# A change to a kernel

A Trainium2 kernel in raw Bass. Each change is traced through the code before it is run; then its result is given, and at the end why.

## The inputs

From the reference program:

~~~python
kernel_name = 'mk_conv_preact_d4_conv_nchw32_r4_824ed0'
~~~

The reference program's inputs, by name, type and shape:

~~~text
x: float32 [16, 32, 64, 64]
L0_conv_weights_r: float32 [4, 32, 32, 8, 16]
L0_conv_weights_i: float32 [4, 32, 32, 8, 16]
L1_conv_gain: float32 [1, 6]
L2_conv_weight: float32 [32, 32, 5, 5]
L3_conv_weights: float32 [32, 32, 64, 64]
~~~

## The kernel

This version passes the check below. Parts that the changes do not touch are left out, as marked.

~~~python
from contextlib import ExitStack
import numpy as np
import concourse.bass as bass
from concourse import mybir
F32 = mybir.dt.float32
F16 = mybir.dt.float16
I32 = mybir.dt.int32
ALU = mybir.AluOpType
ACT = mybir.ActivationFunctionType
AX = mybir.AxisListType
B, C, N = 16, 32, 64
P = 128
Q = B * C // P
IB = P // C
PIX = N * N
CH = 512
NCH = PIX // CH
ROWS = CH // N
SLOT = N // 2
KT = 16
K2 = 8
BAND = 50
L0_BLOCKS = [list(range(0, N - BAND - K2)), list(range(BAND, N - K2)), list(range(N - K2, N)),
             list(range(N - BAND - K2, N - BAND))]
L0_OFF = [0, 6, 12, 20]
KX = sum(len(b) for b in L0_BLOCKS)
SLOT_AT = [[8 * (f // 2) + 2 * k + f % 2 for k in range(4)] for f in range(SLOT // 4)]
PS = 8
NB = 6
KS = 5
# ... lines 31 to 34 left out
START = 32
# ... lines 36 to 47 left out
    kx = np.array(sum(L0_BLOCKS, []))
# ... lines 49 to 67 left out
    for half in range(2):
# ... lines 69 to 85 left out
    ky = np.minimum(y, PS - y).astype(np.float32)
# ... lines 87 to 110 left out
        high = out[k].astype(np.float16)
# ... lines 112 to 123 left out
class Program:
    def __init__(self, nc, ctx, ins, out):
        self.nc, self.ins, self.out, self.names = nc, ins, out, set()
        self.ctx = ctx
        self.X = self.sb(ctx, "X", [P, Q, PIX])
        self.ident = self.sb(ctx, "ident", [P, P])
        self.pair = self.sb(ctx, "pair", [P, P])
# ... lines 131 to 139 left out
        self.banks = ctx.enter_context(nc.psum_tensor("bank", [P, 8, CH], F32))
        self.psum = [self.banks[:, i] for i in range(8)]
        self.zero = self.sb(ctx, "zero", [P, 1])
        self.pace = self.sem("pace")
        self.kf = nc.dram_tensor("kf", (SLOT // 4, 2, P, C // IB, IB * N), F32, kind="Internal").ap()
        self.kf_stored = [self.sem(f"kf_stored{p}") for p in range(2)]
        self.xf = nc.dram_tensor("xf", (Q, 2, C, KT, KX * 2 * IB), F32, kind="Internal").ap()
    def sb(self, ctx, name, shape, dt=F32):
        return ctx.enter_context(self.nc.sbuf_tensor(name, shape, dt))
    def sem(self, name):
        assert name not in self.names
        self.names.add(name)
        return self.ctx.enter_context(self.nc.semaphore(name))
    def keep_warm(self, pe, n):
        for _ in range(n):
# ... lines 155 to 159 left out
        at = (NCH + 2) * q
# ... lines 161 to 168 left out
    def stats_stage(self, name, loads=(), copies=()):
        summed, read, deviation, done = (self.sem(f"{name}_{x}") for x in ("sum", "var", "dev", "norm"))
        gm, sm = self.gm, self.psum[0]
        const = self.sem(f"{name}_const")
        with self.nc.Block() as block:
            @block.sync
            def _(sp):
                for t, n in loads:
                    sp.dma_start(t[:], self.ins[n]).then_inc(const, 16)
                for to, of in copies:
                    sp.dma_start(to, of).then_inc(const, 16)
                if loads or copies:
                    sp.wait_ge(const, 16 * (len(loads) + len(copies)))
            @block.tensor
            def _(pe):
                pe.matmul(sm[:, 0:2 * Q], self.pair[:], self.st[:].rearrange("p q t -> p (q t)"),
                          start=True, stop=True).then_inc(summed, 1)
            @block.scalar
            def _(act):
                act.wait_ge(read, 4)
                act.activation(self.sd[:], self.var[:], ACT.Sqrt, bias=self.eps[:, 0:1]).then_inc(deviation, 1)
            @block.vector
            def _(dve):
                dve.wait_ge(summed, 1)
                dve.tensor_copy(gm[:].rearrange("p q t -> p (q t)"), sm[:, 0:2 * Q]).then_inc(read, 1)
                dve.wait_ge(read, 1)
                dve.tensor_tensor(self.var[:], gm[:, :, 0], gm[:, :, 0], ALU.mult).then_inc(read, 1)
                dve.wait_ge(read, 2)
                dve.tensor_tensor(self.var[:], gm[:, :, 1], self.var[:], ALU.subtract).then_inc(read, 1)
                dve.wait_ge(read, 3)
                dve.tensor_scalar(self.var[:], self.var[:], 0.0, None, ALU.max).then_inc(read, 1)
                dve.wait_ge(deviation, 1)
                dve.reciprocal(self.rstd[:], self.sd[:]).then_inc(done, 1)
                dve.wait_ge(done, 1)
                dve.scalar_tensor_tensor(self.shift[:], gm[:, :, 0], -1.0, self.rstd[:], ALU.mult, ALU.mult)
    def normalise(self, act, dst, q, c, ready, patches=False):
        to, of = dst[:, c * CH:(c + 1) * CH], self.X[:, q, c * CH:(c + 1) * CH]
        if patches:
            to = to.rearrange("p (a y x) -> p a y x", a=PS, x=PS)
            of = of.rearrange("p (y a x) -> p a y x", y=PS, x=PS)
        act.activation(to, of, ACT.Identity,
                       scale=self.rstd[:, bass.ds(q, 1)], bias=self.shift[:, bass.ds(q, 1)]).then_inc(ready, 1)
def kernel_spectra_stage(pr, loads, filt):
    nc, ps = pr.nc, pr.psum
    tiles = C // IB
# ... lines 214 to 227 stand in the diff
            @block.sync
            def _(sp):
                sp.dma_start(fw[:], pr.ins["ks_fw"]).then_inc(first, 16)
                def load(n, p):
                    for g in range(2):
                        at = slice(g * PIX // 2, (g + 1) * PIX // 2)
                        sp.dma_start(src[p][:].rearrange("p c m x -> p (c m x)")[:, at],
                                     pr.ins["L3_conv_weights"][n][:, at]).then_inc(loaded[p][g], 16)
                load(0, 0)
                for t, n in ((fh, "ks_fh"), (fh0, "ks_fh0"), (pr.ident, "ident"), (pr.pair, "pair")):
                    sp.dma_start(t[:], pr.ins[n]).then_inc(const, 16)
                load(1, 1)
                with sp.Fori(0, Q - 1) as i:
                    sp.dma_start(pr.X[:, i, :], x_groups[i]).then_inc(x_loaded, 16)
                    for p in range(2):
                        sp.wait_ge(turned, START + 8 * i + 4 * p + 4)
# ... lines 244 to 250 left out
            def _(pe):
                def transform_rows(n, p, m, nth):
                    for g in range(2):
                        if m == 0:
                            pe.wait_ge(loaded[p][g], 16 * nth + 16)
                        pe.wait_ge(rows_read, START + 8 * n + 4 * m + 2 * g - 2)
                        for c in range(C // 4):
                            for r in range(2):
                                at = slice(r * N, (r + 1) * N)
                                last = pe.matmul(ps[2 * g + r][:, c * N:(c + 1) * N], src[p][at, C // 4 * g + c, m], fw[at],
                                                 start=True, stop=True)
                        last.then_inc(turned, 1)
                def transform_columns(n, p, u):
                    if u == 0:
# ... lines 265 to 282 stand in the diff
                    for u in (0, 1):
                        transform_columns(n - 1, 1 - p, u)
                    transform_rows(n, p, 1, nth)
                    for u in (2, 3):
                        transform_columns(n - 1, 1 - p, u)
                pe.sem_inc(turned, START)
                pe.sem_inc(made, START)
# ... lines 290 to 293 left out
                with pe.Fori(0, tiles // 2 - 1) as i:
# ... lines 295 to 298 left out
                    transform_columns(tiles - 1, 1, u)
            @block.vector
            def _(dve):
# ... lines 302 to 307 stand in the diff
                        n = 2 * i + p
                        for m in range(2):
                            if p == 1:
# ... lines 311 to 313 left out
                                    pr.chunk_stats(dve, i, c, step)
                            if m == 0:
                                dve.wait_ge(made, START + 4 * n - 4)
# ... lines 317 to 324 stand in the diff
            @block.scalar
            def _(act):
                act.sem_inc(made_read, START)
                for p in range(2):
                    act.sem_inc(stored[p], START)
                with act.Fori(0, tiles // 2) as i:
                    for p in range(2):
                        n = 2 * i + p
                        act.wait_ge(stored[p], START + 32 * i)
                        for u in range(4):
                            act.wait_ge(made, START + 4 * n + u + 1)
# ... lines 336 to 339 left out
                        act.wait_ge(made_read, START + 4 * n + 4)
                        for part in range(2):
                            act.dma_start(pr.kf[:, part, :, n, :].rearrange("s p n -> p s n"),
                                          spec[p][:, :, part].rearrange("p s o k -> p s (o k)")).then_inc(stored[p], 16)
class Forward:
    AHEAD = 3
    RING = 4
    def __init__(self, pr, ctx, name, mats, slot_at, rows_by_act, normal_by):
        self.pr, self.slot_at = pr, slot_at
        self.S = len(slot_at)
        self.RW = 2 * 2 * 4 * self.S
        self.fw, self.fh, self.fh0 = mats
# ... lines 352 to 355 left out
        self.at = {u: n for n, u in enumerate(self.units)}
        self.rows_by = ["act" if j in rows_by_act else "dve" for j in range(NCH)]
        self.normal_by = normal_by
        self.turned, self.turned_read, self.high, self.made, self.kept = (
            pr.sem(f"{name}_{n}") for n in ("turned", "turned_read", "high", "made", "kept"))
        self.ready = {e: pr.sem(f"{name}_ready_{e}") for e in ("act", "dve", "pool")}
        self.rows_read = {e: pr.sem(f"{name}_rows_read_{e}") for e in ("act", "dve")}
        self.src = pr.sb(ctx, f"{name}_src", [P, self.RING, CH])
        self.th, self.tl = (pr.sb(ctx, f"{name}_{n}", [P, self.RING, CH], F16) for n in ("th", "tl"))
        self.rows = [pr.sb(ctx, f"{name}_rows{p}", [P, N, 2, 4 * self.S]) for p in range(2)]
    def normal_count(self, e, q, j):
        return sum(self.normal_by(*divmod(m, NCH)) == e for m in range(NCH * q + j + 1))
# ... lines 368 to 384 left out
        ps, width = self.pr.psum, self.fh.shape[-1]
        def product(to, h, l, m):
            pe.matmul(to, h, m[:, 0], start=True, stop=False)
            pe.matmul(to, h, m[:, 1], start=False, stop=False)
            return pe.matmul(to, l, m[:, 0], start=False, stop=True)
# ... lines 390 to 425 left out
        turned = 0
# ... lines 427 to 441 left out
        pr = self.pr
# ... lines 443 to 445 left out
        to, of = self.src[:, (NCH * q + j) % self.RING], pr.X[:, q, j * CH:(j + 1) * CH]
        scale, shift = pr.rstd[:, q:q + 1], pr.shift[:, q:q + 1]
# ... lines 448 to 453 left out
        ps, units = self.pr.psum, self.units
# ... lines 455 to 480 left out
        ps, units = self.pr.psum, self.units
# ... lines 482 to 501 left out
def l0_forward_stage(pr, filt, mats, xb, wb, w_loaded, xb_loaded, y):
    nc, ps = pr.nc, pr.psum
    negated, moved = pr.sem("f0_negated"), [pr.sem(f"f0_moved{g}") for g in range(2)]
    S = KT // 4
    with ExitStack() as ctx:
        def normal_by(q, j):
            return "dve" if j in ((0, 1) if q == 0 else (2,)) else "act" if j in ((2,) if q == 0 else (6,)) else "pool"
        fwd = Forward(pr, ctx, "f0", mats, [[S * k + s for k in range(4)] for s in range(S)], (1, 5), normal_by)
        size = 2 * S * KX * 2 * IB
        xm = [y.rearrange("p t x r b -> p (t x r b)")[:, g * size:(g + 1) * size].rearrange(
            "p (t s x r b) -> p t s x r b", t=2, s=S, x=KX, r=2) for g in range(2)]
        with nc.Block() as block:
            @block.sync
            def _(sp):
                for p in range(2):
                    sp.wait_ge(pr.kf_stored[p], START + 16 * (C // IB))
                for w in range(4):
                    for part, n in enumerate(("L0_conv_weights_r", "L0_conv_weights_i")):
                        to = (w % 2 * 2 + part) * C
                        sp.dma_start(wb[to:to + C, w // 2].rearrange("p o x y -> p (o x y)"),
# ... lines 522 to 560 stand in the diff
                    made = bank[:, 0:IB * 2 * KX].rearrange("p (b k r) -> p k r b", b=IB, r=2)
# ... lines 562 to 573 stand in the diff
                    fwd.normalise(pool, "pool", 0, j)
                for kind, q, i in fwd.units:
                    if kind == 0:
                        fwd.normalise(pool, "pool", *divmod(NCH * q + i + fwd.RING, NCH))
                    else:
                        pool.wait_ge(fwd.kept, S * q + i + 1)
# ... lines 580 to 585 stand in the diff
    used = [len(b) for b in L0_BLOCKS]
    PAIR = 4 * K2
    seq = pr.sem("m0_seq")
    with ExitStack() as ctx:
        scaled = pr.sb(ctx, "c2_scaled", [P, C, KS * KS])
        parts = [pr.sb(ctx, f"c2_part{i}", [P, C, KS * KS], F16) for i in range(2)]
        with nc.Block() as block:
# ... lines 593 to 599 stand in the diff
                            m = PAIR * t + (n + PAIR // 2 * (w % 2)) % PAIR
                            kt, x = m // K2, m % K2
                            if x >= used[w]:
                                continue
                            at = slice(w % 2 * 2 * C, (w % 2 + 1) * 2 * C)
                            last = pe.matmul(ps[m // 16][w * C:(w + 1) * C, m % 16 * 2 * B:(m % 16 + 1) * 2 * B],
                                             wb[at, w // 2, :, x, kt],
                                             xb[at, w // 2, :, kt, x].rearrange("p q r b -> p r q b"),
                                             start=True, stop=True)
                    last.then_inc(mixed, 1)
            def copy_out(copy, t, bank):
                for kt in (2 * bank, 2 * bank + 1):
                    for w in range(4):
                        copy(y[kt % 4 * C:(kt % 4 + 1) * C, t, L0_OFF[w]:L0_OFF[w] + used[w]].rearrange(
                            "p x r b -> p (x r b)"),
# ... lines 615 to 621 stand in the diff
                    dve.wait_ge(mixed, t + 1)
# ... lines 623 to 628 stand in the diff
                    act.wait_ge(mixed, t + 1)
                    copy_out(act.copy, t, 2 * t + 1)
            @block.gpsimd
            def _(pool):
                for p in range(2):
                    pool.wait_ge(pr.kf_stored[p], START + 16 * (C // IB))
                pool.memset(y[:, :, KX:].rearrange("p s x r b -> p s (x r b)"), 0.0)
def l0_inverse_stage(pr, y, mats, loads, copies):
    nc, ps = pr.nc, pr.psum
    HALVES = KT // 8
    G = N // 16
    turned, turned_read, made, made_read = (pr.sem(f"i0_{n}") for n in (
        "turned", "turned_read", "made", "made_read"))
    turned2, turned2_read, pixels, added, step, next_const = (pr.sem(f"i0_{n}") for n in (
        "turned2", "turned2_read", "pixels", "added", "step", "next_const"))
    mh, mw = mats
    with ExitStack() as ctx:
        cols = pr.sb(ctx, "i0_cols", [P, HALVES, 4, IB, C])
        rows = pr.sb(ctx, "i0_rows", [P, N, KT, 2])
# ... lines 648 to 650 left out
            def _(sp):
                for t, n in loads:
                    sp.dma_start(t[:], pr.ins[n]).then_inc(next_const, 16)
                for to, of in copies:
                    sp.dma_start(to, of).then_inc(next_const, 16)
                sp.wait_ge(next_const, 16 * (len(loads) + len(copies)))
# ... lines 657 to 714 left out
            def _(dve):
                for q in range(Q):
                    for phase in range(2):
                        n = 2 * q + phase
                        dve.wait_ge(pixels, n + 1)
                        for h in range(4):
                            c = 2 * h + phase
                            x = pr.X[:, q, c * CH:(c + 1) * CH]
                            dve.tensor_tensor(x, x, ps[4 + h][:], ALU.add).then_inc(added, 1)
                        for h in range(4):
                            dve.wait_ge(added, 4 * n + h + 1)
                            pr.chunk_stats(dve, q, 2 * h + phase, step)
                    pr.group_stats(dve, q, step)
# ... lines 728 to 755 left out
def l3_inverse_stage(pr, xm, mats):
    nc, ps = pr.nc, pr.psum
    SG = SLOT // 4
    turned, first, first_read, made, pixels, added, stored = (pr.sem(f"i3_{n}") for n in (
        "turned", "first", "first_read", "made", "pixels", "added", "stored"))
# ... lines 761 to 774 left out
            def _(sp):
                for c in range(NCH):
                    for q in range(Q):
                        sp.wait_ge(added, Q * c + q + 1)
                        at = slice(c * CH, (c + 1) * CH)
                        sp.dma_start(out_groups[q][:, at], pr.X[:, q, at]).then_inc(stored, 16)
                sp.wait_ge(stored, 16 * NCH * Q)
# ... lines 782 to 860 left out
            def _(act):
                for a in range(SLOT):
                    copy_turned(act, act.copy, 1, a)
                for k in range(SLOT):
                    copy_made(act, act.copy, 1, k)
def l1_edge_stage(pr, means, tables, edge, mm):
    nc, ps = pr.nc, pr.psum
    window, meant = (pr.sem(f"e1_{n}") for n in ("window", "meant"))
    seq, root, picked, spread = (pr.sem(f"e1_{n}") for n in ("seq", "root", "picked", "spread"))
    zeroed = pr.sem("e1_zeroed")
    gained, mask, mats = (pr.sem(f"e1_{n}") for n in ("gained", "mask", "mats"))
# ... lines 872 to 892 left out
            def _(sp):
                sp.dma_start(gain[:], pr.ins["L1_conv_gain"].rearrange("a n -> n a")).then_inc(gained, 16)
            @block.scalar
            def _(act):
                act.wait_ge(seq, 10)
                act.activation(g1[:], g2[:], ACT.Sqrt, bias=sq_eps[:, 0:1]).then_inc(root, 1)
                act.wait_ge(spread, 1)
                for q in range(Q // 2):
                    widen(act.copy, q)
# ... lines 902 to 995 left out
def l1_filter_stage(pr, mm, edge):
    nc, ps = pr.nc, pr.psum
    UNITS, AHEAD, POOL_AHEAD, RING = NCH * Q, 3, 6, 3
    ready = {e: pr.sem(f"p1_ready_{e}") for e in ("act", "dve", "pool")}
    squared = {e: pr.sem(f"p1_squared_{e}") for e in ("act", "dve")}
    turned, turned_read, filtered = (pr.sem(f"p1_{n}") for n in ("turned", "turned_read", "filtered"))
    scaled, finished, added, summed = (pr.sem(f"p1_{n}") for n in ("scaled", "finished", "added", "summed"))
# ... lines 1003 to 1129 left out
            def _(pool):
                for n in range(AHEAD):
                    normalise(pool, "pool", n)
                for n in range(UNITS):
                    pool.wait_ge(scaled, n + 1)
                    x = block_of(n)
                    pool.tensor_tensor(x, x, tmp[n % RING][:], ALU.add).then_inc(finished, 1)
                    normalise(pool, "pool", n + POOL_AHEAD)
class Filter5:
    def __init__(self, pr, ctx):
        self.pr = pr
        self.raw = pr.sb(ctx, "c2_raw", [P, C, KS * KS])
        self.high, self.low = (pr.sb(ctx, f"c2_{n}", [P, 3, 3, 4, C], F16) for n in ("w_high", "w_low"))
# ... lines 1143 to 1147 left out
        self.loaded, self.found, self.spread = (pr.sem(f"c2_{n}") for n in (
            "w_loaded", "w_found", "w_spread"))
# ... lines 1150 to 1153 left out
    def clear(self, dve):
        dve.memset(self.ones[:], 1.0)
        dve.memset(self.high[:], 0.0)
        dve.memset(self.low[:], 0.0)
# ... lines 1158 to 1170 left out
    def find_power(self, dve):
# ... lines 1172 to 1177 left out
        dve.wait_ge(self.found, 2)
        dve.tensor_scalar(power[:, 1:2].bitcast(I32), power[:, 0:1].bitcast(I32), 0x7F800000, None,
                          ALU.bitwise_and).then_inc(self.found, 1)
# ... lines 1181 to 1187 stand in the diff
        dve.wait_ge(seq, 1)
        dve.tensor_copy(parts[0][:].rearrange(flat), scaled[:].rearrange(flat)).then_inc(seq, 1)
# ... lines 1190 to 1205 stand in the diff
    conv, added, step, scales = (pr.sem(f"c2_{n}") for n in ("conv", "added", "step", "scales"))
    HALF = CH // HN
    TILES = IB * HN // HALF
    PADS = 9
    with ExitStack() as ctx:
# ... lines 1211 to 1213 left out
        with nc.Block() as block:
            def row_parity(b, p):
                return p // 2 if b % 2 == 0 else 1 - p // 2
            def parity(q, b, p):
                ry, cx = row_parity(b, p), p % 2
# ... lines 1219 to 1221 left out
            def pad(eng, copy, q, b):
                eng.wait_ge(ready[b], 4 * q + 4)
                for p in range(4):
                    at, ry = slice(p * C, (p + 1) * C), row_parity(b, p)
# ... lines 1226 to 1267 left out
            def _(pool):
                for b in range(IB):
                    pool.sem_inc(low[b], START)
                with pool.Fori(1, Q) as q:
                    for b in range(IB):
                        low_part(pool, q, b)
# ... lines 1274 to 1281 left out
                        def product(odd, oy, ky, kx, t, rows, start, stop):
                            b = 2 * pair + odd
                            w = ((filt.high, filt.high, filt.low), (filt.high_odd, filt.high_odd, filt.low_odd))[odd][t]
                            d = (rh, rl, rh)[t]
                            y, x = HALF * half + 2 - ky, 2 - kx
                            return pe.matmul(ps[2 * n + (oy + odd) % 2][2 * oy * C:2 * (oy + 1) * C, :],
                                             w[rows, ky, kx, 2 * oy:2 * oy + 2].rearrange("p o c -> p (o c)"),
                                             d[rows, q, b, y:y + HALF, x:x + HN], start=start, stop=stop)
# ... lines 1290 to 1304 left out
            def _(dve):
# ... lines 1306 to 1317 left out
                with dve.Fori(0, Q) as q:
                    for n in range(TILES // 2):
                        half = n // 2
                        if n == 2:
                            dve.wait_ge(added, START + 32 * q + 16)
# ... lines 1323 to 1326 left out
                        for odd, oy, ox in np.ndindex(2, 2, 2):
                            b = 2 * (n % 2) + odd
                            at = slice(b * C, (b + 1) * C)
                            o = 2 * oy + ox
                            x = pr.X[at, q, :].rearrange("p (y r x s) -> p y r x s", r=2, x=HN, s=2)[
                                :, HALF * half:HALF * half + HALF, oy, :, ox]
                            of = ps[2 * n + (oy + odd) % 2][o * C:(o + 1) * C, :]
                            dve.scalar_tensor_tensor(x, of.rearrange("p (y x) -> p y x", x=HN),
                                                     filt.power[at, 2:3], x, ALU.mult, ALU.add).then_inc(added, 1)
                    dve.wait_ge(added, START + 32 * q + 32)
# ... lines 1337 to 1343 stand in the diff
        fwd = Forward(pr, ctx, "f3", mats, SLOT_AT, (3, 7), normal_by)
# ... lines 1345 to 1352 stand in the diff
            @block.vector
            def _(dve):
                fwd.low_parts(dve)
            @block.scalar
            def _(act):
                fwd.high_parts(act, lambda q, s, bank: act.copy(
                    xm[:, s, :, :, IB * q:IB * q + IB], bank[:].rearrange("p (b r k) -> p k r b", b=IB, r=2)))
            @block.gpsimd
# ... lines 1361 to 1465 stand in the diff
def four_layers(nc, ins, out, stop=None):
    with ExitStack() as ctx:
        pr = Program(nc, ctx, ins, out)
        last_fwd, fwd_loads = matrices(pr, ctx, [(n, [P, 2, P]) for n in ("l3_fw16", "l3_fh16", "l3_fh016")], F16)
        last_inv, inv_loads = matrices(pr, ctx, [("l3_ih", [P, P]), ("l3_first", [P, P]), ("l3_iw", [P, 2 * N])])
        last_loads = fwd_loads + inv_loads
        with ExitStack() as first:
            filt = Filter5(pr, first)
            with ExitStack() as layer:
                fwd, fwd_loads = matrices(pr, layer, [("l0_fw", [P, 2, 4 * KT]), ("l0_fh", [P, 2, 2 * KX])], F16)
                inv, inv_loads = matrices(pr, layer, [("l0_ih", [P, P]), ("l0_iw", [P, N])])
                kernel_spectra_stage(pr, fwd_loads + inv_loads + last_loads, filt)
                pr.stats_stage("n0")
                y = pr.sb(layer, "l0_y", [P, KT // 4, P // 4, 2, B])
                with ExitStack() as inner:
                    w_loaded, xb_loaded = pr.sem("l0_weights"), pr.sem("l0_xb_loaded")
                    xb = pr.sb(inner, "l0_xb", [P, 2, Q, KT, K2, 2, IB])
# ... lines 1483 to 1490 left out
                l0_inverse_stage(pr, y, inv, mean_loads + table_loads, filt.odd_copies())
# ... lines 1492 to 1499 left out
            l2_stage(pr, filt)
        if stop == 2: return dump(pr)
# ... lines 1502 to 1512 stand in the diff
    with pr.nc.Block() as block:
        @block.sync
        def _(sp):
            og = pr.out.rearrange("(q b) c h w -> q (b c) (h w)", b=IB)
            for q in range(Q):
                sp.dma_start(og[q], pr.X[:, q, :]).then_inc(s, 16)
            sp.wait_ge(s, 64)
# ... lines 1520 to 1532 left out
~~~

## The check

Each version is built for the chip and then run in the instruction-level simulator with its race detector on. The run must end, and the outputs must be finite and agree with the reference within bounds. A version can fail by a data race, a semaphore race, a deadlock, NaN or inf, wrong values, a read of memory that it has not written, or a refusal by the build. The simulator fills memory that was never written with NaN and refuses most reads of bytes that still belong to an earlier tile.

## Change 1, to the kernel above

~~~diff
--- before.py
+++ after.py
@@ -214,14 +214,14 @@
     QUADS = SLOT // 4
     const, first, loaded = pr.sem("ks_const"), pr.sem("ks_first"), [[pr.sem(f"ks_load{p}{g}") for g in range(2)] for p in range(2)]
     x_loaded, layer_const = pr.sem("ks_x"), pr.sem("ks_layer_const")
-    turned, rows_read = pr.sem("ks_turned"), pr.sem("ks_rows_read")
+    turned, rows_read, cleared = pr.sem("ks_turned"), pr.sem("ks_rows_read"), pr.sem("ks_cleared")
     made, made_read = pr.sem("ks_made"), pr.sem("ks_made_read")
     stored, step, eps = pr.kf_stored, pr.sem("ks_step"), pr.sem("ks_eps")
     x_groups = pr.ins["x"].rearrange("(q b) c h w -> q (b c) (h w)", b=IB)
     with ExitStack() as ctx:
         spec = [pr.sb(ctx, f"ks_spec{p}", [P, QUADS, 2, IB, N]) for p in range(2)]
         src = [pr.sb(ctx, f"ks_src{p}", [P, C // 2, 2, P]) for p in range(2)]
-        rows = [pr.sb(ctx, f"ks_rows{p}", [P, 2, 2 * SLOT, C]) for p in range(2)]
+        rows = [pr.sb(ctx, f"ks_rows{p}", [P, 2, 2 * QUADS + 4, 4 * C]) for p in range(2)]
         fw = pr.sb(ctx, "ks_fw", [P, N])
         fh, fh0 = (pr.sb(ctx, f"ks_{n}", [P, 2, P]) for n in ("fh", "fh0"))
         with nc.Block() as block:
@@ -265,18 +265,18 @@
                         pe.wait_ge(rows_read, START + 8 * n + 8)
                     pe.wait_ge(made_read, START + 4 * n + u - 1)
                     banks = [ps[4 + 2 * (u % 2) + j] for j in range(2)]
-                    def product(f, m, j, part, slots, mats):
-                        half, at = slice(j * N, (j + 1) * N), SLOT * part + 4 * f
-                        to = (f % 2 * 2 + m) * P
-                        return pe.matmul(banks[j][0:slots * C, to:to + P],
-                                         rows[p][half, m, at:at + slots].rearrange("p s c -> p (s c)"), mats[half, part],
-                                         start=part == 0, stop=part == 1)
+                    def product(f, m, j, part, at, mats, start, stop):
+                        half, to = slice(j * N, (j + 1) * N), (f % 2 * 2 + m) * P
+                        return pe.matmul(banks[j][:, to:to + P], rows[p][half, m, at], mats[half, part],
+                                         start=start, stop=stop)
                     for f in (2 * u, 2 * u + 1):
-                        for m, part, j in np.ndindex(2, 2, 2):
-                            last = product(f, m, j, part, 4, fh)
-                    if u == 0:
-                        for m, part, j in np.ndindex(2, 2, 2):
-                            last = product(0, m, j, part, 1, fh0)
+                        of = [(QUADS * part + f, fh, part) for part in range(2)]
+                        if f == 0:
+                            of = [(2 * QUADS + 2 * part + k, (fh, fh0)[k], part) for k in range(2) for part in range(2)]
+                        for m in range(2):
+                            for k, (at, mats, part) in enumerate(of):
+                                for j in range(2):
+                                    last = product(f, m, j, part, at, mats, k == 0, k == len(of) - 1)
                     last.then_inc(made, 1)
                 def tile(n, p, nth):
                     transform_rows(n, p, 0, nth)
@@ -302,6 +302,9 @@
                 dve.memset(pr.eps[:], GN_EPS).then_inc(eps, 1)
                 dve.memset(pr.zero[:], 0.0).then_inc(eps, 1)
                 filt.clear(dve)
+                for p in range(2):
+                    dve.memset(rows[p][:, :, 2 * QUADS:2 * QUADS + 4], 0.0).then_inc(cleared, 1)
+                dve.wait_ge(cleared, 2)
                 dve.sem_inc(rows_read, START)
                 with dve.Fori(0, tiles // 2) as i:
                     for p in range(2):
@@ -317,8 +320,13 @@
                             for g in range(2):
                                 dve.wait_ge(turned, START + 4 * n + 2 * m + g + 1)
                                 for r in range(2):
-                                    dve.tensor_copy(rows[p][:, m, :, C // 2 * g + r:C // 2 * (g + 1):2],
-                                                    ps[2 * g + r][:].rearrange("p (c n) -> p n c", n=N)
+                                    of = ps[2 * g + r][:].rearrange("p (c t n) -> p t c n", t=2, n=SLOT)
+                                    to = rows[p][:, m].rearrange("p f (c s) -> p f c s", s=4)[
+                                        :, :, C // 2 * g + r:C // 2 * (g + 1):2]
+                                    dve.tensor_copy(to[:, 0:2 * QUADS],
+                                                    ps[2 * g + r][:].rearrange("p (c f s) -> p f c s", c=C // 4, s=4))
+                                    dve.tensor_copy(to[:, 2 * QUADS:2 * QUADS + 3:2, :, 1:4], of[:, :, :, 1:4])
+                                    dve.tensor_copy(to[:, 2 * QUADS + 1:2 * QUADS + 4:2, :, 0], of[:, :, :, 0]
                                                     ).then_inc(rows_read, 1)
                     pr.group_stats(dve, i, step)
                 filt.find_largest(dve)
@@ -522,39 +530,35 @@
                                      pr.ins[n][w].rearrange("i o x y -> i (o x y)")).then_inc(w_loaded, 16)
                 for q in range(Q - 1):
                     sp.wait_ge(negated, S * q + S)
-                    for part in range(2):
-                        for k in range(4):
-                            sp.dma_start(pr.xf[q, part, :, S * k:S * k + S].rearrange("c k n -> c (k n)"),
-                                         xm[q % 2][k * C:(k + 1) * C, part].rearrange("p s k r b -> p (s k r b)")
-                                         ).then_inc(moved[q % 2], 16)
-                    sp.wait_ge(moved[q % 2], 128 * (q // 2) + 128)
+                    for k in range(4):
+                        sp.dma_start(pr.xf[q, :, :, S * k:S * k + S].rearrange("t c k n -> c t (k n)"),
+                                     xm[q % 2][k * C:(k + 1) * C].rearrange("p t s k r b -> p t (s k r b)")
+                                     ).then_inc(moved[q % 2], 16)
+                    sp.wait_ge(moved[q % 2], 64 * (q // 2) + 64)
                     for w in range(4):
-                        for part in range(2):
-                            to = (w % 2 * 2 + part) * C
-                            n = len(L0_BLOCKS[w])
-                            sp.dma_start(xb[to:to + C, w // 2, q, :, 0:n].rearrange("c k x r b -> c k (x r b)"),
-                                         pr.xf[q, part, :, :, L0_OFF[w] * 2 * IB:(L0_OFF[w] + n) * 2 * IB]
-                                         ).then_inc(xb_loaded, 16)
+                        to = w % 2 * 2 * C
+                        n = len(L0_BLOCKS[w])
+                        sp.dma_start(xb[to:to + 2 * C, w // 2, q, :, 0:n].rearrange("c k x r b -> c k (x r b)"),
+                                     pr.xf[q].rearrange("t c k n -> (t c) k n")[
+                                         :, :, L0_OFF[w] * 2 * IB:(L0_OFF[w] + n) * 2 * IB]).then_inc(xb_loaded, 16)
             @block.tensor
             def _(pe):
                 filt.spread_largest(pe)
                 fwd.products(pe)
-            def last_group(eng, copy, blocks):
+            def last_group(eng, copy, pieces):
                 eng.wait_ge(negated, S * Q)
-                for w in blocks:
+                for piece in pieces:
+                    w, part, k = piece // 8, piece // 4 % 2, piece % 4
                     n = len(L0_BLOCKS[w])
-                    for part in range(2):
-                        to = (w % 2 * 2 + part) * C
-                        for k in range(4):
-                            copy(xb[to:to + C, w // 2, Q - 1, S * k:S * k + S, 0:n].rearrange(
-                                "c s x r b -> c s (x r b)"),
-                                xm[(Q - 1) % 2][k * C:(k + 1) * C, part, :, L0_OFF[w]:L0_OFF[w] + n].rearrange(
-                                    "c s x r b -> c s (x r b)"))
+                    to = (w % 2 * 2 + part) * C
+                    copy(xb[to:to + C, w // 2, Q - 1, S * k:S * k + S, 0:n].rearrange("c s x r b -> c s (x r b)"),
+                         xm[(Q - 1) % 2][k * C:(k + 1) * C, part, :, L0_OFF[w]:L0_OFF[w] + n].rearrange(
+                             "c s x r b -> c s (x r b)"))
             @block.scalar
             def _(act):
                 def keep(q, s, bank):
                     if s == 0 and q >= 2:
-                        act.wait_ge(moved[q % 2], 128 * (q // 2))
+                        act.wait_ge(moved[q % 2], 64 * (q // 2))
                     if s == 0 and q == 0:
                         for p in range(2):
                             act.wait_ge(pr.kf_stored[p], START + 16 * (C // IB))
@@ -562,12 +566,12 @@
                     act.copy(xm[q % 2][:, 0, s], made)
                     return act.copy(xm[q % 2][:, 1, s, :, 1, :], made[:, :, 0, :])
                 fwd.high_parts(act, keep)
-                last_group(act, act.copy, (0, 1))
+                last_group(act, act.copy, range(0, 11))
             @block.vector
             def _(dve):
                 filt.find_power(dve)
                 fwd.low_parts(dve)
-                last_group(dve, dve.tensor_copy, (2, 3))
+                last_group(dve, dve.tensor_copy, range(11, 24))
             @block.gpsimd
             def _(pool):
                 for j in range(fwd.RING):
@@ -580,6 +584,7 @@
                         pool.tensor_tensor(xm[q % 2][:, 1, i, :, 0, :],
                                            pr.zero[:].unsqueeze(2).broadcast_to([P, KX, IB]),
                                            xm[q % 2][:, 0, i, :, 1, :], ALU.subtract).then_inc(negated, 1)
+                last_group(pool, pool.tensor_copy, range(24, 32))
 def l0_mix_stage(pr, filt, xb, wb, w_loaded, xb_loaded, y):
     nc, ps = pr.nc, pr.psum
     mixed = pr.sem("m0_mixed")
@@ -593,7 +598,7 @@
             @block.tensor
             def _(pe):
                 pe.wait_ge(w_loaded, 16 * 8)
-                pe.wait_ge(xb_loaded, 16 * 8 * (Q - 1))
+                pe.wait_ge(xb_loaded, 16 * 4 * (Q - 1))
                 for t in range(KT // 4):
                     for n in range(PAIR):
                         for w in range(4):
@@ -615,7 +620,9 @@
                             ps[bank][w * C:(w + 1) * C, kt % 2 * CH // 2:kt % 2 * CH // 2 + used[w] * 2 * B])
             @block.vector
             def _(dve):
-                filt.lay_out(dve, scaled, parts, seq)
+                filt.split(dve, scaled, parts, seq)
+                dve.wait_ge(seq, 2)
+                filt.lay_out(dve.tensor_copy, filt.high, parts[0])
                 for p in range(2):
                     dve.wait_ge(pr.kf_stored[p], START + 16 * (C // IB))
                 for t in range(KT // 4):
@@ -623,6 +630,8 @@
                     copy_out(dve.tensor_copy, t, 2 * t)
             @block.scalar
             def _(act):
+                act.wait_ge(seq, 3)
+                filt.lay_out(act.copy, filt.low, parts[1])
                 for p in range(2):
                     act.wait_ge(pr.kf_stored[p], START + 16 * (C // IB))
                 for t in range(KT // 4):
@@ -1181,7 +1190,7 @@
         dve.wait_ge(self.found, 3)
         dve.tensor_scalar(power[:, 2:3], power[:, 1:2], 1.0 / (W_UP * X_UP), None, ALU.mult)
         dve.reciprocal(power[:, 3:4], power[:, 1:2])
-    def lay_out(self, dve, scaled, parts, seq):
+    def split(self, dve, scaled, parts, seq):
         flat = "p o y -> p (o y)"
         dve.tensor_scalar(scaled[:].rearrange(flat), self.raw[:].rearrange(flat), self.power[:, 3:4], W_UP,
                           ALU.mult, ALU.mult).then_inc(seq, 1)
@@ -1190,16 +1199,14 @@
         dve.wait_ge(seq, 2)
         dve.tensor_tensor(parts[1][:].rearrange(flat), scaled[:].rearrange(flat), parts[0][:].rearrange(flat),
                           ALU.subtract).then_inc(seq, 1)
-        dve.wait_ge(seq, 3)
+    def lay_out(self, copy, to, of):
         def taps(d):
             k = [k for k in range(3) if 0 <= d + 2 * k < KS]
             return slice(k[0], k[-1] + 1), slice(d + 2 * k[0], d + 2 * k[-1] + 1, 2)
-        for to, of in zip((self.high, self.low), parts):
-            for ry, cx, oy, ox in np.ndindex(2, 2, 2, 2):
-                at = slice((2 * ry + cx) * C, (2 * ry + cx + 1) * C)
-                (ky, jy), (kx, jx) = taps(oy - ry), taps(ox - cx)
-                dve.tensor_copy(to[at, ky, kx, 2 * oy + ox, :],
-                                of[at].rearrange("c o (y x) -> c y x o", x=KS)[:, jy, jx, :])
+        for ry, cx, oy, ox in np.ndindex(2, 2, 2, 2):
+            at = slice((2 * ry + cx) * C, (2 * ry + cx + 1) * C)
+            (ky, jy), (kx, jx) = taps(oy - ry), taps(ox - cx)
+            copy(to[at, ky, kx, 2 * oy + ox, :], of[at].rearrange("c o (y x) -> c y x o", x=KS)[:, jy, jx, :])
 def l2_stage(pr, filt):
     nc, ps = pr.nc, pr.psum
     ready, padded, high, low = ([pr.sem(f"c2_{n}{b}") for b in range(IB)] for n in ("ready", "padded", "high", "low"))
@@ -1337,7 +1344,7 @@
                     for c in range(NCH // 2, NCH):
                         pr.chunk_stats(dve, q, c, step)
                     pr.group_stats(dve, q, step)
-def l3_forward_stage(pr, mats, xm, kf, loaded):
+def l3_forward_stage(pr, mats, xm, kf0, loaded0, xp0, zeroed):
     with ExitStack() as ctx:
         def normal_by(q, j):
             return "dve" if q == 0 and j < 2 else "act" if q == 0 and j == 2 else "pool"
@@ -1345,8 +1352,7 @@
         with pr.nc.Block() as block:
             @block.sync
             def _(sp):
-                for g in range(len(kf)):
-                    load_kernel_spectra(sp, pr, kf[g], g, loaded[g])
+                load_kernel_spectra(sp, pr, kf0, 0, 0, loaded0)
             @block.tensor
             def _(pe):
                 fwd.products(pe)
@@ -1361,105 +1367,129 @@
             def _(pool):
                 for m in range(NCH * Q):
                     fwd.normalise(pool, "pool", *divmod(m, NCH))
-def load_kernel_spectra(sp, pr, to, g, loaded):
-    i, p = divmod(g, 2)
-    for j in range(2):
-        at = (2 * p + j) * C
-        sp.dma_start(to[:, j].rearrange("p o k -> p (o k)"),
-                     pr.kf[2 * i:2 * i + 2, :, at:at + C].rearrange("s t c n k -> (s t) c (n k)")).then_inc(loaded, 16)
-def l3_mix_stage(pr, xm, kf, loaded):
+                    if m in (NCH, 2 * NCH):
+                        k = m // NCH
+                        pool.wait_ge(fwd.ready["pool"], fwd.normal_count("pool", k, 0))
+                        pool.memset(xp0[2 * C * (k - 1):2 * C * k, :, :, 2 - k], 0.0).then_inc(zeroed, 1)
+                        pool.wait_ge(zeroed, k)
+def load_kernel_spectra(sp, pr, to, i, pair, loaded):
+    of = pr.kf.rearrange("(i f) t (c s) n k -> i (f t c) s (n k)", f=2, s=4)
+    sp.dma_start(to[:].rearrange("p j o k -> p j (o k)"), of[i, :, 2 * pair:2 * pair + 2]).then_inc(loaded, 16)
+def l3_mix_stage(pr, xm, kf0, loaded, xp0, zeroed):
     nc, ps = pr.nc, pr.psum
-    PAIRS = SLOT // 4
-    UNITS = 2 * PAIRS
+    PAIRS = SLOT // 8
+    UNITS = 4
     H = N // 2
     staged, copied, mixed, mixed_read, fix = (pr.sem(f"m3_{n}") for n in (
         "staged", "copied", "mixed", "mixed_read", "fix"))
-    zeroed = [pr.sem(f"m3_zeroed{p}") for p in range(2)]
     with ExitStack() as ctx:
-        xp = [pr.sb(ctx, f"m3_xp{p}", [P, 2, H, 2, 2 * B]) for p in range(2)]
-        kf = kf + [pr.sb(ctx, "m3_kf2", [P, 2, C, N])]
-        def spectrum(u, j, s2):
-            g, half = divmod(u, 2)
-            at = (2 * (g % 2) + j) * C
-            return xm[at:at + C, 2 * (g // 2) + s2, H * half:H * half + H]
-        def real(u, j, s2):
-            return xp[u % 2][2 * s2 * C:(2 * s2 + 1) * C, j, :, s2]
-        def imaginary(u, j, s2):
-            return xp[u % 2][(2 * s2 + 1) * C:(2 * s2 + 2) * C, j, :, s2]
-        def clear(eng, half):
-            eng.memset(xp[half][0:2 * C, :, :, 1], 0.0)
-            return eng.memset(xp[half][2 * C:P, :, :, 0], 0.0)
+        kf = [kf0, pr.sb(ctx, "m3_kf1", [P, 2, C, N])]
+        by_act = ((1, 1),)
+        xp = [xp0, pr.sb(ctx, "m3_xp1", [P, 2, H, 2, 2 * B])]
+        def spectrum(i, l, j, s2):
+            at = (2 * (l // 2) + j) * C
+            return xm[at:at + C, 2 * i + s2, H * (l % 2):H * (l % 2) + H]
+        def real(l, j, s2):
+            return xp[l % 2][2 * s2 * C:(2 * s2 + 1) * C, j, :, s2]
+        def imaginary(l, j, s2):
+            return xp[l % 2][(2 * s2 + 1) * C:(2 * s2 + 2) * C, j, :, s2]
         with nc.Block() as block:
             @block.sync
             def _(sp):
-                load_kernel_spectra(sp, pr, kf[2], 2, loaded[2])
-                for g in range(3, PAIRS):
-                    sp.wait_ge(mixed, 2 * (g - 3) + 2)
-                    load_kernel_spectra(sp, pr, kf[g % 3], g, loaded[g % 3])
-            @block.gpsimd
-            def _(pool):
-                for half in range(2):
-                    clear(pool, half).then_inc(zeroed[half], 1)
+                load_kernel_spectra(sp, pr, kf[1], 0, 1, loaded[1])
+                with sp.Fori(1, PAIRS) as i:
+                    for p in range(2):
+                        sp.wait_ge(mixed, START + UNITS * i + 2 * p - 2)
+                        load_kernel_spectra(sp, pr, kf[p], i, p, loaded[p])
             @block.vector
             def _(dve):
-                for u in range(UNITS):
-                    if u >= 2:
-                        dve.wait_ge(mixed, u - 1)
+                def stage(i, l, to_act=()):
                     for j in range(2):
-                        dve.tensor_copy(real(u, j, 0), spectrum(u, j, 0).rearrange("p k r b -> p k (r b)"))
+                        dve.tensor_copy(real(l, j, 0), spectrum(i, l, j, 0).rearrange("p k r b -> p k (r b)"))
                         for s2 in range(2):
-                            of, to = spectrum(u, j, s2), imaginary(u, j, s2)
+                            if (j, s2) in to_act:
+                                continue
+                            of, to = spectrum(i, l, j, s2), imaginary(l, j, s2)
                             dve.tensor_copy(to[:, :, B:2 * B], of[:, :, 0, :])
                             last = dve.tensor_scalar(to[:, :, 0:B], of[:, :, 1, :], -1.0, None, ALU.mult)
-                    if u < 2:
+                    return last
+                for l in range(UNITS):
+                    if l >= 2:
+                        dve.wait_ge(mixed, START + l - 1)
+                    last = stage(0, l, by_act if l == 0 else ())
+                    if l < 2:
                         last.then_inc(fix, 1)
-                        dve.wait_ge(fix, u + 1)
-                        dve.memset(real(u, 0, 0)[:, 0, B:2 * B], 0.0)
-                        dve.memset(imaginary(u, 0, 0)[:, 0, 0:B], 0.0)
-                        last = dve.tensor_copy(imaginary(u, 0, 0)[:, 0, B:2 * B], xm[0:C, 0, H * u, 1, :])
+                        dve.wait_ge(fix, l + 1)
+                        dve.memset(real(l, 0, 0)[:, 0, B:2 * B], 0.0)
+                        dve.memset(imaginary(l, 0, 0)[:, 0, 0:B], 0.0)
+                        last = dve.tensor_copy(imaginary(l, 0, 0)[:, 0, B:2 * B], xm[0:C, 0, H * l, 1, :])
                     last.then_inc(staged, 1)
+                with dve.Fori(1, PAIRS) as i:
+                    for l in range(UNITS):
+                        dve.wait_ge(mixed, START + UNITS * i + l - 1)
+                        stage(i, l).then_inc(staged, 1)
             @block.tensor
             def _(pe):
+                pe.sem_inc(mixed, START)
                 pr.keep_warm(pe, 16)
-                for u in range(UNITS):
-                    g, half = divmod(u, 2)
-                    if u < 2:
-                        pe.wait_ge(zeroed[u], 1)
-                    if half == 0:
-                        pe.wait_ge(loaded[g % 3], 32 * (g // 3) + 32)
-                    pe.wait_ge(staged, u + 1)
-                    pe.wait_ge(copied, u + 1)
-                    if u >= 2:
-                        pe.wait_ge(mixed_read, u - 1)
-                    pe.sem_inc(pr.pace, 1)
-                    for m in range(H):
-                        for j in range(2):
-                            at = (2 * (g % 2) + j) * C
-                            last = pe.matmul(ps[4 * half + m // 8][at:at + C, m % 8 * N:(m % 8 + 1) * N],
-                                             kf[g % 3][:, j, :, H * half + m],
-                                             xp[half][:, j, m].rearrange("p s n -> p (s n)"),
-                                             start=True, stop=True)
-                    last.then_inc(mixed, 1)
+                pe.wait_ge(zeroed, 2)
+                with pe.Fori(0, PAIRS) as i:
+                    for l in range(UNITS):
+                        p, half = l // 2, l % 2
+                        if half == 0:
+                            pe.wait_ge(loaded[p], 16 * i + 16)
+                        pe.wait_ge(staged, UNITS * i + l + 1)
+                        pe.wait_ge(copied, UNITS * i + l + 1)
+                        pe.wait_ge(mixed_read, START + UNITS * i + l - 1)
+                        pe.sem_inc(pr.pace, 1)
+                        for m in range(H):
+                            for j in range(2):
+                                at = (2 * p + j) * C
+                                last = pe.matmul(ps[4 * half + m // 8][at:at + C, m % 8 * N:(m % 8 + 1) * N],
+                                                 kf[p][:, j, :, H * half + m],
+                                                 xp[half][:, j, m].rearrange("p s n -> p (s n)"),
+                                                 start=True, stop=True)
+                        last.then_inc(mixed, 1)
             @block.scalar
             def _(act):
-                def read(u):
-                    act.wait_ge(mixed, u + 1)
-                    g, half = divmod(u, 2)
-                    at = slice(g % 2 * 2 * C, (g % 2 + 1) * 2 * C)
+                act.sem_inc(mixed_read, START)
+                def stage(i, l):
+                    for j in range(2):
+                        c = act.copy(real(l, j, 1), spectrum(i, l, j, 1).rearrange("p k r b -> p k (r b)"))
+                    c.then_inc(copied, 1)
+                def read(i, l):
+                    act.wait_ge(mixed, START + UNITS * i + l + 1)
+                    p, half = l // 2, l % 2
                     for m in range(4):
+                        at = slice(p * 2 * C, (p + 1) * 2 * C)
                         k = H * half + 8 * m
-                        c = act.copy(xm[at, g // 2 * 2:g // 2 * 2 + 2, k:k + 8].rearrange("p s k r b -> p k s (r b)"),
+                        c = act.copy(xm[at, bass.ds(2 * i, 2), k:k + 8].rearrange("p s k r b -> p k s (r b)"),
                                      ps[4 * half + m][at, :].rearrange("p (k s n) -> p k s n", s=2, n=2 * B))
                     c.then_inc(mixed_read, 1)
-                for u in range(UNITS):
-                    if u >= 2:
-                        act.wait_ge(mixed, u - 1)
-                    for j in range(2):
-                        c = act.copy(real(u, j, 1), spectrum(u, j, 1).rearrange("p k r b -> p k (r b)"))
-                    c.then_inc(copied, 1)
-                    if u:
-                        read(u - 1)
-                read(UNITS - 1)
+                for l in range(UNITS):
+                    if l >= 2:
+                        act.wait_ge(mixed, START + l - 1)
+                    if l == 0:
+                        for j, s2 in by_act:
+                            of, to = spectrum(0, l, j, s2), imaginary(l, j, s2)
+                            act.copy(to[:, :, B:2 * B], of[:, :, 0, :])
+                            act.activation(to[:, :, 0:B], of[:, :, 1, :], ACT.Copy, scale=-1.0)
+                    if l == 1:
+                        act.wait_ge(zeroed, 2)
+                        for at, s2 in ((slice(0, 2 * C), 1), (slice(2 * C, P), 0)):
+                            act.copy(xp[1][at, :, :, s2], xp[0][at, :, :, s2])
+                    stage(0, l)
+                    if l:
+                        read(0, l - 1)
+                with act.Fori(1, PAIRS) as i:
+                    for l in range(UNITS):
+                        act.wait_ge(mixed, START + UNITS * i + l - 1)
+                        stage(i, l)
+                        if l:
+                            read(i, l - 1)
+                        else:
+                            read(i - 1, UNITS - 1)
+                read(PAIRS - 1, UNITS - 1)
 def matrices(pr, ctx, shapes, dt=F32):
     tiles = [pr.sb(ctx, f"c_{n}", shape, dt) for n, shape in shapes]
     return tiles, [(t, n) for t, (n, _) in zip(tiles, shapes)]
@@ -1502,11 +1532,12 @@
         with ExitStack() as layer:
             xm = pr.sb(layer, "xm", [P, SLOT // 4, N, 2, B])
             with ExitStack() as inner:
-                kf = [pr.sb(inner, f"m3_kf{p}", [P, 2, C, N]) for p in range(2)]
-                loaded = [pr.sem(f"m3_load{p}") for p in range(3)]
+                kf0 = pr.sb(inner, "m3_kf0", [P, 2, C, N])
+                xp0 = pr.sb(inner, "m3_xp0", [P, 2, N // 2, 2, 2 * B])
+                loaded, zeroed = [pr.sem(f"m3_load{p}") for p in range(2)], pr.sem("m3_zeroed")
                 pr.stats_stage("n3")
-                l3_forward_stage(pr, last_fwd, xm, kf, loaded)
-                l3_mix_stage(pr, xm, kf, loaded)
+                l3_forward_stage(pr, last_fwd, xm, kf0, loaded[0], xp0, zeroed)
+                l3_mix_stage(pr, xm, kf0, loaded, xp0, zeroed)
             l3_inverse_stage(pr, xm, last_inv)
 def dump(pr):
     s = pr.sem("dump")
~~~

### Trace

1. Hunks in order.
 - `kernel_spectra_stage`: new semaphore `cleared`; `rows` becomes `[P, 2, 2*QUADS+4, 4*C]`; the column products use whole 128-wide slots and accumulate `fh` and `fh0` for f = 0.
 - DVE there: two memsets of slots 16..19, then three copies per (g, r) out of `ps[2*g+r]`.
 - `l0_forward_stage`: fewer, larger DMAs through `xf` on `moved` and `xb_loaded`; `last_group` split in 32 pieces over ACT, DVE and Pool.
 - `l0_mix_stage` and `Filter5`: `lay_out` split between DVE (`high`) and ACT (`low`), on `seq`.
 - `l3_forward_stage`: loads only `kf0`; Pool clears `xp0` on `zeroed`.
 - `load_kernel_spectra` and `l3_mix_stage`: one DMA per pair, two `kf` buffers, `Fori` loops, START offsets on `mixed` and `mixed_read`.
 - `four_layers`: allocations of `kf0`, `xp0`, `loaded`, `zeroed`.

2. Constants: C = 32, N = 64, SLOT = 32, QUADS = 8, CH = 512. `rows[p][:, m]` is [128, 20, 128]. Per p the growth is from 2·64·32·4 = 16384 B to 2·20·128·4 = 20480 B, so 8192 B for both. The peak total cannot be formed, since many allocations are left out.

3. Products: for f = 1..7, `of` is slots f and 8+f with `fh`. For f = 0 it is (16, fh, 0), (18, fh, 1), (17, fh0, 0), (19, fh0, 1). Start is set at k = 0, stop at k = 3. Is one accumulation group cut by another's start in the same bank? j selects `banks[j]`, so the two interleaved j groups lie in different banks, and m finishes before the next m begins. The Trainium skill's PSUM page says a start clears bits and not data, so finished columns stay. Closed. Each lhsT is [64, 128] and the output all 128 partitions: legal.

4. Who writes slots 16..19? The memset zeroes them, `cleared` reaches 2, and the wait stands before `sem_inc(rows_read, START)`. Slots 16 and 18 then get s = 1..3; 17 and 19 get s = 0. So `fh` sees zero at s = 0, and `fh0` sees zero at s = 1..3. The sum is the old overwrite. Closed.

5. Shapes of the three copies. `to = rows[p][:, m].rearrange("p f (c s) -> p f c s", s=4)` is [128, 20, 32, 4]; the channel slice for g = 0, r = 0 is 0:16:2, eight channels, giving [128, 20, 8, 4]. `of` is `"p (c t n) -> p t c n"`: 512 = 8·2·32, giving [128, 2, 8, 32].
 - Second copy: `to[:, 16:19:2, :, 1:4]` is [128, 2, 8, 3]; `of[:, :, :, 1:4]` is [128, 2, 8, 3]. Equal.
 - Third copy: [128, 2, 8] on both sides. Equal.
 - First copy: `to[:, 0:2 * QUADS]` is [128, 16, 8, 4]. The source is `ps[...].rearrange("p (c f s) -> p c f s", c=C // 4, s=4)`: c = 8, s = 4, f = 16, giving [128, 8, 16, 4]. Unequal.

6. Does anything make the first copy's dimensions agree? The destination order is f, c, s; the source order is c, f, s, and no further rearrange follows. The replaced line had `"p (c n) -> p n c"`, [128, 64, 8] against [128, 64, 8]. The total, 512 per partition, agrees, so only a shape comparison objects. If streamed by position, destination element 32 is (f=1, c=0, s=0), while source element 32 is (c=0, f=8, s=0). The bytes would thus be permuted: slot 1 would receive channel 0's slot groups 8..15 as if they were channels. For f = 1..7 the products then use wrong channels and slots, and `kf` is wrong. The line fails either way.

7. Which way? The surrounding code brings both sides of a copy to identical shapes even where it changes no order: `"p q t -> p (q t)"` in the stats, `"p s k r b -> p k s (r b)"` against `"p (k s n) -> p k s n"` in `read`. That pattern suits a builder that compares shapes, but no printed line states the check.

8. `l0_forward_stage`: per q four DMAs add 64 to `moved[q % 2]`; q = 0 waits 64, q = 2 waits 128; ACT for q = 2 waits 64 and for q = 3 waits 64. Loads: 4 per q over 3 groups, 192 = 16·4·3. Pieces 0..10, 11..23, 24..31 cover 32. Pool waits for `negated` of S·Q before its copies, which orders its own cores. Closed.

9. `lay_out`: `parts[0]` is complete at seq 2 and `parts[1]` at seq 3; DVE waits 2 and ACT waits 3. Destinations `high` and `low` are distinct. Closed.

10. `kf` load: the output partition is now c·4+s, and the loader splits `(c s)` with s = 4. (f t c) gives 128 partitions, with s and (n k) behind it, matching `[P, 2, C*N]`. Closed.

11. `l3_mix_stage`: unit u = 4i+l. Stage at i = 1, l = 0 waits START+3, so units 0..2 are done, and buffer 0 (last used by unit 2) is free. At i = 3, l = 3 the wait is START+14, unit 13 done. SP at i = 1, p = 0 waits START+2, so both users of `kf[0]` are done; p = 1 waits START+4. PE waits `mixed_read` START+u-1, meaning units to u-2 are read. PE issues START before waiting, so no cycle shows.

12. `xp` zeros: Pool clears [0:64, s=1] at m = 8 and [64:128, s=0] at m = 16. ACT copies those never-restaged regions to `xp[1]` after `zeroed` 2 and before `copied` for l = 1. PE also waits for `zeroed`. Imaginary (1, 1) of unit 0 is written by ACT ahead of `copied`. Closed.

13. The one fault is the first copy of step 5, certain on every schedule. The build should meet it first, as operands of unequal shape; if the builder counts only elements, wrong values would follow. A refusal is the likelier forecast.

Verdict before the run: the build refuses it (chance of passing: 4 in 100).

### Result

The version passed the check. It also gave the right result on a Trainium2 chip.

## Why change 1 passed

A near version failed with a data race:

~~~text
RaceCondition: Single-core race (core 0)
WRITE(ks_rows0) without proper synchronization with prior op WRITE(ks_rows0) which is DVE instruction #6, but this WRITE is only synchronized with DVE instructions through #0.
Prior Instruction I-799 : DVE Memset out=[dt.float32@ks_rows0_set+2048:[[5120, 128], [2560, 2], [1, 512]]] mode=Const constant=0 
Current Instruction I-818 : DVE TensorCopy out=[dt.float32@ks_rows0_set+2049:[[5120, 128], [256, 2], [8, 8], [1, 3]]] in=[dt.float32@bank_set+1:[[4096, 128], [32, 2], [64, 8], [1, 3]]] 
~~~

From that version to this one (the hunks that bear on the fault; 2 others are left out):

~~~diff
--- before.py
+++ after.py
@@ -215,5 +215,5 @@
     const, first, loaded = pr.sem("ks_const"), pr.sem("ks_first"), [[pr.sem(f"ks_load{p}{g}") for g in range(2)] for p in range(2)]
     x_loaded, layer_const = pr.sem("ks_x"), pr.sem("ks_layer_const")
-    turned, rows_read = pr.sem("ks_turned"), pr.sem("ks_rows_read")
+    turned, rows_read, cleared = pr.sem("ks_turned"), pr.sem("ks_rows_read"), pr.sem("ks_cleared")
     made, made_read = pr.sem("ks_made"), pr.sem("ks_made_read")
     stored, step, eps = pr.kf_stored, pr.sem("ks_step"), pr.sem("ks_eps")
@@ -303,5 +304,6 @@
                 filt.clear(dve)
                 for p in range(2):
-                    dve.memset(rows[p][:, :, 2 * QUADS:2 * QUADS + 4], 0.0)
+                    dve.memset(rows[p][:, :, 2 * QUADS:2 * QUADS + 4], 0.0).then_inc(cleared, 1)
+                dve.wait_ge(cleared, 2)
                 dve.sem_inc(rows_read, START)
                 with dve.Fori(0, tiles // 2) as i:
~~~

The easiest place to break was the region of `rows` that is first zeroed and then partly overwritten. The memsets of `rows[p][:, :, 2 * QUADS:2 * QUADS + 4]` and the copies into `to[:, 2 * QUADS:2 * QUADS + 3:2, :, 1:4]` both run on DVE.

In the near version the memsets had no increment. The message names a Memset at offset 2048, which is 16·128, the start of slot 16, and a TensorCopy at 2049, which is slot 16 with s = 1. It calls the copy synchronized only through DVE instruction #0, while the memset is #6. Program order on DVE did not satisfy the checker. That rule comes from the message.

Here each memset carries `.then_inc(cleared, 1)`, and `dve.wait_ge(cleared, 2)` precedes the `Fori` and its copies. Two increments, both required, so both tiles are clear. That the near version would give bad zeros on a chip was not run.

The `f == 0` sums also hold: `start` is true only at `k == 0`, the two `j` groups use separate banks, and all four terms of one `m` end before the next `m` starts. By the Trainium skill's PSUM page, a start clears the bank's bits but leaves finished data.

The full slots carry (c s), as the spectra loader expects.

The trace in hindsight. Steps 5 to 7 went wrong. They claim a first-copy source ordered c, f, s. Such an order would have put wrong channels in the slots that the products of f = 1 to 7 read, as step 6 itself says, which the passing values and the correct chip result rule out. The source in the line is `"p (c f s) -> p f c s"`: [128, 16, 8, 4], equal to `to[:, 0:2 * QUADS]`. The order was not checked again against the line, although the forecast hung on two letters. The neighbouring `"p (c t n) -> p t c n"` and the slot-first destination should have prompted that recheck.

Step 7 then assumed a builder refusal while admitting that no printed line stated the check. Step 13 called the supposed fault certain on every schedule and a refusal the likelier outcome; there was no such fault.

Step 4 quoted the right wait but used it only to show that zeros exist. It never asked whether two overlapping writes on DVE need a semaphore, which was the real risk. Step 3's accumulation argument holds, and so do the counts of steps 2, 8 and 11.

To carry over. When a memset is followed by partial writes to the same SBUF bytes on DVE, find the wait that covers the memset, or an explicit drain, before those writes. Before forecasting a failure from a rearrange pattern, copy it again from the line and recompute both shapes.
